# A change to a kernel

A Trainium2 kernel in raw Bass. Each change is traced through the code before it is run; then its result is given, and at the end why.

## The inputs

From the reference program:

~~~python
kernel_name = 'mk_perceiver_d1_seqx_r2_9a9650'
~~~

The reference program's inputs, by name, type and shape:

~~~text
x: float32 [16, 64, 512]
ctx_768: float32 [16, 1601, 384]
L0_xattn_ln1_g: float32 [512]
L0_xattn_ln1_b: float32 [512]
L0_xattn_ln2_g: float32 [384]
L0_xattn_ln2_b: float32 [384]
L0_xattn_Wq: float32 [512, 512]
L0_xattn_bq: float32 [512]
L0_xattn_Wk: float32 [384, 512]
L0_xattn_bk: float32 [512]
L0_xattn_Wv: float32 [384, 512]
L0_xattn_bv: float32 [512]
L0_xattn_Wo: float32 [512, 512]
L0_xattn_bo: float32 [512]
L0_attn_Wq: float32 [512, 512]
L0_attn_bq: float32 [512]
L0_attn_Wk: float32 [512, 512]
L0_attn_bk: float32 [512]
L0_attn_Wv: float32 [512, 512]
L0_attn_bv: float32 [512]
L0_attn_Wo: float32 [512, 512]
L0_attn_bo: float32 [512]
L0_attn_rel_emb: float32 [1023, 32]
L0_ffn_W1: float32 [2048, 512]
L0_ffn_b1: float32 [2048]
L0_ffn_W2: float32 [512, 2048]
L0_ffn_b2: float32 [512]
~~~

## The kernel

This version passes the check below. Parts that the changes do not touch are left out, as marked.

~~~python
from contextlib import ExitStack
import concourse.bass as bass
from concourse import mybir
F32 = mybir.dt.float32
F16 = mybir.dt.float16
BF16 = mybir.dt.bfloat16
ALU = mybir.AluOpType
ACT = mybir.ActivationFunctionType
AX = mybir.AxisListType
P = 128
def build_program(nc, A, out):
    B, L, D = A["x"].shape
    _, S, DC = A["ctx_768"].shape
    E = A["L0_xattn_Wq"].shape[1]
    ROWS = B * L
    NT = ROWS // P
    KD, KC, KE = D // P, DC // P, E // P
    FT = S // P
    TAIL = S - FT * P
    NJ = FT + 1
    NP = B // 2
    CH = 4
    NCH = (NJ + CH - 1) // CH
    NL = (NJ + 1) // 2
    LEAD = 6
    STATS_AT = [0, 2, 2, 2, 2, 2, 3]
# ... lines 27 to 33 stand in the diff
    ctx = ExitStack()
    with ctx:
        def sb(name, shape, dt=F32):
            return ctx.enter_context(nc.sbuf_tensor(name, shape, dt))
        def sem(name):
            return ctx.enter_context(nc.semaphore(name))
        bank = [ctx.enter_context(nc.psum_tensor(f"bank{i}", [P, 512], F32)) for i in range(2)]
        s_ps = ctx.enter_context(nc.psum_tensor("s_ps", [P, 2048], F32))
        scores_ps = [s_ps[:, 0:1024], s_ps[:, 1024:2048]]
        u_ps = ctx.enter_context(nc.psum_tensor("u_ps", [P, 512], F32))
# ... lines 44 to 57 stand in the diff
        vec = sb("vec", [P, NVEC])
        vec_s = sb("vec_s", [P, NVEC])
# ... lines 60 to 71 left out
        def carve(at, shape, dt=F32):
            size = 1
            for n in shape[1:]:
                size *= n
            size *= mybir.dt.size(dt)
            assert at % 4 == 0 and at + size <= AREA, (at, size)
            v = area[0:shape[0], at // 4:(at + size + 3) // 4]
            v = v if dt == F32 else v.bitcast(dt)
            if len(shape) > 2:
                letters = "abcde"[:len(shape) - 1]
                v = v.rearrange(f"p ({' '.join(letters)}) -> p {' '.join(letters)}", **{l: n for l, n in zip(letters[1:], shape[2:])})
            return v, at + (size + 3) // 4 * 4
        at = 0
        wq, at = carve(at, [P, KD, E])
        wk, at = carve(at, [P, KC, E])
        wqT, at = carve(at, [P, KE, D])
        wkT, at = carve(at, [P, KE, DC + 1])
        wqk, at = carve(at, [P, KD, DC + 1])
        xwo, _ = carve(0, [P, KE, D])
# ... lines 91 to 97 stand in the diff
        ln_ve, ln_at = carve(ln_at, [P, NT])
# ... lines 99 to 116 stand in the diff
        small, at = carve(at, [P, 80])
        DENSE_BIG = at
        WPIECE = 4 * F // 4
        wsum_raw, _ = carve(0, [P, 4, WPIECE])
        def pair(shape, dt=F32):
            nonlocal at
            v0, at = carve(at, shape, dt)
            v1, at = carve(at, shape, dt)
            return [v0, v1]
        a_sb, at = carve(at, [P, KC, ROWS])
        raw = pair([P, 2, NJ, DC])
        y, free = carve(at - 2 * NJ * DC * 4, [P, NT, D])
        padded, free = carve(free, [P, KC + KD + KE, 32])
# ... lines 130 to 132 left out
        yw, _ = carve(at - 2 * KC * CH * P * 4, [P, D])
        pb, at = carve(at, [P, NK])
# ... lines 135 to 140 left out
        mx, at = carve(at, [P, NCH])
        mone, at = carve(at, [P, 1])
        mq, at = carve(at, [P, 1])
        ebias, at = carve(at, [P, 1])
        zs, at = carve(at, [P, 3])
        zt, at = carve(at, [P, 1])
        rz, at = carve(at, [P, 2])
        pT = yT_all[:, KC, :].rearrange("p (s k) -> p s k", k=P)
        NSLOT = ROWS // P
        at = 0
        awq, at = carve(at, [P, KD, D])
        awk, at = carve(at, [P, KD, D])
        awv, at = carve(at, [P, KD, D])
        awo, at = carve(at, [P, KD, D])
        cnat, at = carve(at, [P, DC])
        assert at <= DENSE_KEPT
# ... lines 157 to 162 stand in the diff
        yT, at = carve(at, [P, KD, P])
        q2T, at = carve(at, [P, KD, P])
        k2T, at = carve(at, [P, KD, P])
# ... lines 166 to 172 stand in the diff
        ctxT, at = carve(at, [P, KD, P])
# ... lines 174 to 191 stand in the diff
        WSUM, WSCALE, WTHR, WNTHR, BMAX, FS, FINV, BEXP = 56, 28, 30, 32, 39, 40, 41, 42
        ksc = sm(48, KD)
        skew = nc.dram_tensor("skew", (P, H * REL), F32, kind="Internal").ap()
        ws, wr, ww = bank[0], bank[1], max_ps
# ... lines 196 to 202 stand in the diff
                    "xvo_taken padding_zeroed vectors_padded part_rows_ps part_rows_out").split()
        names += ("key_stats_done key_moments_done negmu_ready var_ready rstd_ready key_normed key_normed_v key_turned "
# ... lines 205 to 212 stand in the diff
        names += ("q_ps q_taken k_ps k_taken v_ps v_taken relative_ps relative_taken skew_stored skew_loaded").split()
# ... lines 214 to 222 left out
        wraw_loaded = [sem(f"wraw_loaded{i}") for i in range(4)]
# ... lines 224 to 233 stand in the diff
        PT_USES = [(k, q, g) for k in range(NP + 2) for q, g in ((k - 1, 0), (k - 2, NCH), (k - 1, 1), (k - 1, 2), (k - 1, 3))
# ... lines 235 to 250 stand in the diff
        def stat_at(u, j):
# ... lines 252 to 270 left out
        @block.sync
# ... lines 272 to 279 stand in the diff
                b = p % 2
                for u in range(2):
                    if 2 * k < FT:
                        full = ctx_in[2 * p + u, 0:FT * P, :].rearrange("(p j) d -> p j d", j=FT)
                        sp.dma_start(raw[b][:, u, 2 * k:2 * k + 2, :], full[:, 2 * k:2 * k + 2, :]).then_inc(raw_loaded[b][k], 16)
                    else:
                        sp.dma_start(raw[b][0:TAIL, u, FT, :], ctx_in[2 * p + u, FT * P:S, :]).then_inc(raw_loaded[b][k], 16)
            def load_next(p, k):
                sp.wait_ge(s["tile_weighted"], NJ * (p - 2) + min(2 * k + 2, NJ))
# ... lines 289 to 296 stand in the diff
            for k in range(NL):
                load_pair(1, k)
            def load_for_sum(i):
                if i >= 4:
                    sp.wait_ge(s["wsum_done"], 2 * (i - 3))
                src = w_piece(i)
                sp.dma_start(wsum_raw[:, i % 4, :].rearrange("p (c e) -> p c e", c=src.shape[1]), src).then_inc(wsum_loaded[i % 4], 16)
            sp.wait_ge(s["a_ready"], 2 * KC)
# ... lines 305 to 313 stand in the diff
                for k in range(NL):
                    load_next(p, k)
                    if p in (4, 5) and k in (2, 5):
                        load_for_sum(2 * p - 4 + (k - 2) // 3)
# ... lines 318 to 336 stand in the diff
                sp.dma_start(skew, gs.rearrange("p h r -> p (h r)")).then_inc(s["skew_stored"], 16)
            def skew_load(t):
                sp.wait_ge(s["skew_stored"], 16 * (t + 1))
                for v in range(2):
                    src = bass.AP(tensor=skew.tensor, offset=v * L * H * REL + L - 1, ap=[[H * REL - 1, L], [REL, H], [1, L]])
                    sp.dma_start(rsk[v * L:(v + 1) * L, :, :], src).then_inc(s["skew_loaded"], 16)
            def store(t):
                wait_alone(sp, s["out_ready"], t + 1)
                sp.dma_start(out_rows[rows(t), :], ot).then_inc(s["stored"], 16)
            def dense(t, proj, att, ffn):
# ... lines 347 to 355 stand in the diff
            sp.wait_ge(s["stored"], 16 * NT)
        @block.gpsimd
        def _(pool):
            pool.memset(ones_f[:, :], 1.0).then_inc(s["consts_ready"], 1)
            pool.memset(minus_half[:, :], -0.5).then_inc(s["consts_ready"], 1)
            pool.wait_ge(s["consts_ready"], 2)
            pool.affine_select(out=ident_f[:, :], in_=ones_f[:, :], compare_op=ALU.is_equal, fill=0.0, base=0,
                               pattern=[[-1, P]], channel_multiplier=1).then_inc(s["ident_ready"], 1)
# ... lines 364 to 368 left out
            def rstd(p, g):
                b, n = p % 2, 4 if g < NB - 1 else 2
                sl = slice(4 * g, 4 * g + n)
                pool.wait_ge(s["var_ready"], NB * p + g + 1)
                pool.tensor_tensor(rs[b][:, sl], ve[b][:, sl], minus_half[:, 0:n], ALU.pow).then_inc(s["rstd_ready"], 1)
                pool.wait_ge(s["negmu_ready"], NB * p + g + 1)
                pool.wait_ge(s["rstd_ready"], NB * p + g + 1)
            def norm(p, j, u):
# ... lines 377 to 384 stand in the diff
                    pool.wait_ge(s["xvo_taken"], WO_OUT + XVO_ROW)
# ... lines 386 to 403 left out
            def dense(t, proj, att, ffn):
                if proj:
                    pw(VE1, RS1, t, "ln1_var", "ln1_rstd")
                if att:
                    pool.wait_ge(s["ln2_var"], t)
                    pool.tensor_tensor(ln2_r[:, t - 1:t], sm(VE2), minus_half[:, 0:1], ALU.pow).then_inc(s["ln2_rstd"], 1)
                if ffn:
                    pool.wait_ge(s["att_out_taken"], t - LF + 1)
                    at_least(pool, s["out_ready"], t - LF)
                    pool.tensor_tensor(xb2, tile(t - LF), fb2, ALU.add).then_inc(s["residual2_ready"], 1)
# ... lines 414 to 442 stand in the diff
                    act.wait_ge(s["xT_ready"], t + 1)
                    act.copy(yT_all[:, :, t * P:(t + 1) * P], xb3[t % 3][:, :].rearrange("p (c r) -> p c r", c=KD)).then_inc(s["yT_out"], 1)
            def xvo_out(i, src):
                act.wait_ge(s["xvo_ps"], i + 1)
# ... lines 447 to 454 stand in the diff
                else:
# ... lines 456 to 462 stand in the diff
            def magnitude(i, half):
                if half == 0:
                    act.wait_ge(wsum_loaded[i % 4], 16 * (i // 4 + 1))
                part = wsum_raw[:, i % 4, half * WPIECE // 2:(half + 1) * WPIECE // 2]
                act.activation(part, part, ACT.Abs, bias=0.0, scale=1.0, accum_out=sm(WSUM + 2 * i + half)).then_inc(s["wsum_done"], 1)
# ... lines 468 to 477 left out
            def exps(q, part):
                act.wait_ge(s["exp_bias_ready"], q + 1)
                src, sl = ((s_ps[:, 0:CH * P], slice(0, CH * P)), (max_ps[:, 0:TAIL], slice(FT * P, NK)),
# ... lines 481 to 487 left out
                at_least(act, s["tile_weighted"], before)
# ... lines 489 to 538 left out
            def k_out(t):
# ... lines 540 to 542 left out
                for m in range(KD):
                    act.activation(k2T[:, m, :], ww[:, m * P:(m + 1) * P], ACT.Identity, bias=ksc[:, m:m + 1],
                                   scale=DH ** -0.5).then_inc(s["k_taken"], 1)
            def g_out(t):
                act.wait_ge(s["relative_ps"], t + 1)
                at_least(act, s["skew_stored"], 16 * t)
                for h in (2, 3, 0, 1):
                    act.copy(gs[:, KD * h:KD * (h + 1), :].rearrange("p a b -> p (a b)"), hbank[h]).then_inc(s["relative_taken"], 1)
            def z_out(t):
# ... lines 552 to 612 stand in the diff
            ins.then_inc(s["part_rows_ps"], 1)
# ... lines 614 to 616 left out
            def sum_parts(dst, i, m, n):
                pe.wait_ge(s["part_rows_out"], i + 1)
                for e in range(n):
                    ins = pe.matmul(dst[:, e:e + 1], part_rows[0:m, i, e * P:(e + 1) * P], ones_f[0:m, 0:1], start=True, stop=True)
# ... lines 621 to 626 stand in the diff
                    ins = pe.matmul(tb[c][:, 0:DC + 1], wqT[:, e, c * P:(c + 1) * P], wkT[:, e, :], start=(e == 0), stop=(e == KE - 1))
                ins.then_inc(s["query_weights_ps"], 1)
# ... lines 629 to 644 left out
            def fold(h, m, dst):
                if m == 0:
                    pe.wait_ge(s["yT_out"], NT // 2 * (h + 1))
                    pe.wait_ge(s["query_weights_out"], OUT_C)
                for c in range(KD):
                    ins = pe.matmul(dst[:, :], wqk[:, c, m * P:(m + 1) * P], yT_all[:, c, h * 512:(h + 1) * 512], start=(c == 0), stop=(c == KD - 1))
# ... lines 651 to 663 stand in the diff
                    for e in range(KE):
                        ins = pe.matmul(dst[:, :], wvT[:, e, m * P:(m + 1) * P], xwo[:, e, :], start=(e == 0), stop=(e == KE - 1))
# ... lines 666 to 669 left out
            def extra(j):
                kind, i = EXTRA[j]
                dst = (u_ps, max_ps)[j % 2]
# ... lines 673 to 709 left out
            def scores(p, ch):
# ... lines 711 to 738 left out
            def weighted(q, j):
# ... lines 740 to 742 left out
                if j % CH == 0:
                    pe.wait_ge(s["pt_taken"], PT_COUNT[q, j // CH] + 1)
                for u in range(2):
                    ins = pe.matmul(u_ps[u * L:(u + 1) * L, 0:DC], pT[0:m, j % NSLOT, u * L:(u + 1) * L], raw[b][0:m, u, j, :],
                                    start=(j == 0), stop=(j == NJ - 1))
# ... lines 748 to 763 stand in the diff
                pe.wait_ge(s["context_scaled"], r + 1)
# ... lines 765 to 767 left out
            for p in range(NP + 2):
                q, r = p - 1, p - 2
                for b in range(NB):
# ... lines 771 to 793 left out
                    if p < NP and b == NB - 1:
# ... lines 795 to 811 stand in the diff
                    ins = pe.matmul(ws[:, :], cT[:, c, rows(t)], xwvo[:, c, :], start=(c == 0), stop=(c == KC - 1))
                ins.then_inc(s["xattn_ps"], 1)
            def att_scores(t):
                pe.wait_ge(s["k_taken"], KD * (t + 1))
                pe.wait_ge(s["q_taken"], KD * (t + 1))
                at_least(pe, s["values_taken"], t)
                at_least(pe, s["probs_taken"], 2 * t)
                for c in range(KD):
                    for v in range(2):
                        for h in range(HC):
# ... lines 822 to 836 left out
            def att_turn(t):
# ... lines 838 to 843 left out
            def y_turn(t):
                pe.wait_ge(s["y_ready"], t + 1)
                for c in range(KD):
                    ins = pe.transpose(ws[:, c * P:(c + 1) * P], yn[:, c * P:(c + 1) * P], ident_f[:, :])
                ins.then_inc(s["y_turned"], 1)
# ... lines 849 to 855 stand in the diff
                for f in range(KF // 4 * quarters[0], KF // 4 * (quarters[-1] + 1)):
# ... lines 857 to 860 left out
            def att_values(t):
# ... lines 862 to 879 left out
            def att_o(t):
                pe.wait_ge(s["values_taken"], t + 1)
                for c in range(KD):
                    ins = pe.matmul(ws[:, :], ctxT[:, c, :], awo[:, c, :], start=(c == 0), stop=(c == KD - 1))
# ... lines 884 to 889 stand in the diff
                    for h in range(HC):
                        ins = pe.matmul(hbank[h][:, c * REL:(c + 1) * REL], q2T[h * DH:(h + 1) * DH, c, :], relT[h * DH:(h + 1) * DH, :],
                                        start=True, stop=True)
                ins.then_inc(s["relative_ps"], 1)
            def values(t):
# ... lines 895 to 906 left out
                ins.then_inc(s["z_turned"], 1)
# ... lines 908 to 960 stand in the diff
            def stats(w):
                p, j = w // NJ, w % NJ
                b, m = p % 2, P if j < FT else TAIL
                if w == 0:
                    dve.wait_ge(s["padding_set"], 2)
# ... lines 966 to 973 left out
                if j % 2 or j == NJ - 1:
                    g = j // 2
                    sl = slice(4 * g, 4 * g + (4 if g < NB - 1 else 2))
# ... lines 977 to 989 stand in the diff
                src = (x_sb, y)[i]
                half = range(NT // 2 * h, NT // 2 * (h + 1))
# ... lines 992 to 1002 left out
            def row_norm(i, h):
                src = (x_sb, y)[i]
# ... lines 1005 to 1020 left out
                dve.tensor_scalar(a_sb[:, c, h * 512:(h + 1) * 512], src[:, :], u_const[:, c:c + 1], cols("xattn_ln2_g", c), ALU.add,
                                  ALU.mult).then_inc(s["a_ready"], 1)
# ... lines 1023 to 1056 left out
            def context(r):
                dve.wait_ge(s["tile_weighted"], NJ * (r + 1))
                dve.wait_ge(s["reciprocal_ready"], r + 1)
                at_least(dve, s["pt_turned"], PT_COUNT[r - 1, NCH] + 1 if r >= 1 else 0)
                dve.tensor_scalar(cnat, u_ps[:, 0:DC], rz[:, r % 2:r % 2 + 1], None, ALU.mult).then_inc(s["context_scaled"], 1)
            chain = [0]
            def link(ins):
                chain[0] += 1
# ... lines 1065 to 1072 stand in the diff
                dve.tensor_reduce(small[0:1, 45:46], max_ps[0:1, 2 * P:3 * P], AX.X, ALU.max).then_inc(s["b1_max_step"], 1)
                dve.wait_ge(s["b1_max_step"], 2)
                dve.tensor_scalar(ksc[:, :], vec[:, VEC["attn_bk"][0]:VEC["attn_bk"][0] + KD], DH ** -0.5, None, ALU.mult).then_inc(s["b1_step"], 1)
                link(dve.tensor_scalar(sm(WTHR, 2), sm(WSCALE, 2), 1.0 / (F * D), 1e-8, ALU.mult, ALU.max))
                dve.tensor_scalar(sm(WNTHR, 2), sm(WTHR, 2), -0.5, None, ALU.mult).then_inc(s["wthr_ready"], 1)
                dve.wait_ge(s["wthr_ready"], 1)
# ... lines 1079 to 1090 stand in the diff
                for b in range(NB):
# ... lines 1092 to 1107 left out
                    if 0 <= r and b == 1:
# ... lines 1109 to 1126 stand in the diff
                dve.bn_stats(sm(stat, 6), src).then_inc(s[a], 1)
                wait_alone(dve, s[a], t + 1)
                dve.bn_aggr(sm(mvc, 2), sm(stat, 6)).then_inc(s[b], 1)
                dve.wait_ge(s[b], t + 1)
                dve.tensor_scalar(sm(vec_), sm(mvc + 1), EPS, None, ALU.add).then_inc(s[c_], 1)
# ... lines 1132 to 1199 left out
            def result(t):
# ... lines 1201 to 1203 left out
                dve.scalar_tensor_tensor(out=ot, in0=u_ps[:, :], scalar=sm(FINV), in1=xb2, op0=ALU.mult, op1=ALU.add).then_inc(s["out_ready"], 1)
            def dense(t, proj, att, ffn):
                if ffn:
                    z_low(t - LF)
# ... lines 1208 to 1233 stand in the diff
                    z_norm(t + 1 - LF)
# ... lines 1235 to 1237 left out
def kernel(**inputs):
    import numpy as _np
# ... lines 1240 to 1248 stand in the diff
    out = nc.dram_tensor("out_dram", inputs["x"].shape, _mybir.dt.float32, kind="ExternalOutput").ap()
    build_program(nc, args, out)
    return _run(nc, [arrays], core_ids=[0]).results[0]["out_dram"]
~~~

## The check

Each version is built for the chip and then run in the instruction-level simulator with its race detector on. The run must end, and the outputs must be finite and agree with the reference within bounds. A version can fail by a data race, a semaphore race, a deadlock, NaN or inf, wrong values, a read of memory that it has not written, or a refusal by the build. The simulator fills memory that was never written with NaN and refuses most reads of bytes that still belong to an earlier tile.

## Change 1, to the kernel above

~~~diff
--- before.py
+++ after.py
@@ -27,7 +27,7 @@
     NB = (NJ + 1) // 2
     NK = FT * P + TAIL
     WARM = 20
-    LF = 8
+    LF = 2
     SMALL_AT = 6
     SCALE = float(E) ** -0.5
     EPS = 1e-5
@@ -44,14 +44,13 @@
         max_ps = ctx.enter_context(nc.psum_tensor("max_ps", [P, 512], F32))
         ones_f = sb("ones_f", [P, P])
         ident_f = sb("ident_f", [P, P])
-        ident_h = sb("ident_h", [P, P], F16)
         minus_half = sb("minus_half", [P, 16])
         x_sb = sb("x_sb", [P, NT, D])
         VEC = {}
         rows = 0
         for key, n in (("xattn_ln1_g", KD), ("xattn_ln1_b", KD), ("xattn_bq", KE), ("xattn_bk", KE),
                        ("xattn_ln2_g", KC), ("xattn_ln2_b", KC), ("xattn_bv", KE), ("attn_bq", KD),
-                       ("attn_bk", KD), ("ffn_b1", A["L0_ffn_b1"].shape[0] // P)):
+                       ("attn_bk", KD), ("ffn_b1", A["L0_ffn_W1_turned"].shape[1] // P)):
             VEC[key] = (rows, n)
             rows += n
         NVEC = rows
@@ -91,7 +90,6 @@
         xwv, _ = carve(KD * E * 4, [P, KC, E])
         wvT, _ = carve((KD + KC) * E * 4, [P, KE, DC])
         DENSE_KEPT = at
-        vec_rows, _ = carve(at, [NVEC, P])
         xwvo, at = carve(at, [P, KC, D])
         ln_st, ln_at = carve(at, [P, NT, 6])
         ln_mv, ln_at = carve(ln_at, [P, NT, 2])
@@ -99,18 +97,16 @@
         ln_r, ln_at = carve(ln_at, [P, NT])
         abv, _ = carve(at, [P, D])
         xvo_bias, at = carve(at, [P, D])
-        F = A["L0_ffn_b1"].shape[0]
+        F = A["L0_ffn_W1_turned"].shape[1]
         KF = F // P
-        H = D // A["L0_attn_rel_emb"].shape[1]
+        H = D // A["L0_attn_rel_emb_turned"].shape[0]
         DH = D // H
         HC = P // DH
         HP = H // 2
         REL = 2 * L
-        MAXP = (A["L0_attn_rel_emb"].shape[0] + 1) // 2
+        MAXP = (A["L0_attn_rel_emb_turned"].shape[1] + 1) // 2
         rows16, _ = carve(at, [P, 5, H])
-        rel_rows, at = carve(at, [REL, HC, DH])
         relT, at = carve(at, [P, REL])
-        anti_f, at = carve(at, [P, P])
         xbo, at = carve(at, [P, D])
         abo, at = carve(at, [P, D])
         fb2, at = carve(at, [P, D])
@@ -157,6 +153,7 @@
         at = DENSE_BIG
         w1T, at = carve(at, [P, KD, F], F16)
         w2T, at = carve(at, [P, KF, D], F16)
+        wraw = pair([P, WPIECE])
         ln2_mv, at = carve(at, [P, NT, 2])
         ln2_r, at = carve(at, [P, NT])
         yn, at = carve(at, [P, D])
@@ -166,7 +163,6 @@
         v2, at = carve(at, [P, 2, D // 2])
         gs, at = carve(at, [P, H, REL])
         rsk, at = carve(at, [P, H, L])
-        early_wraw = [carve(at + i * WPIECE * 4, [P, WPIECE])[0] for i in range(2)]
         ssb, at = carve(at, [P, H, L])
         psb, at = carve(at, [P, H, L])
         ptT, at = carve(at, [P, HP, P])
@@ -174,18 +170,14 @@
         zn, at = carve(at, [P, D])
         zh, at = carve(at, [P, KD, P], F16)
         zl, at = carve(at, [P, KD, P], F16)
-        wneg, _ = carve(at, [P, WPIECE], F16)
-        wter = [carve(at + (i + 1) * WPIECE * 2, [P, WPIECE], F16)[0] for i in range(3)]
+        xb2, at = carve(at, [P, D])
+        xc, at = carve(at, [P, D])
+        wraw += [carve(at + i * WPIECE * 4, [P, WPIECE])[0] for i in range(2)]
         gf, at = carve(at, [P, KF, P])
         gh, at = carve(at, [P, KF, P], F16)
         gl, at = carve(at, [P, KF, P], F16)
-        xb2, at = carve(at, [P, D])
-        ot, at = carve(at, [P, D])
-        xc, at = carve(at, [P, D])
-        wraw = [None, None]
-        for i in range(2):
-            wraw[i], at = carve(at, [P, WPIECE])
-        wraw += early_wraw
+        ot, _ = carve(at, [P, D])
+        wneg, at = carve(at, [P, WPIECE], F16)
         def sm(a, n=1):
             return small[:, a:a + n]
         STAT1, MV1, VE1, RS1, STAT2, MV2, VE2, RS2 = 0, 6, 8, 9, 10, 16, 18, 19
@@ -196,7 +188,7 @@
         hbank = [s_ps[:, 512 * i:512 * (i + 1)] for i in range(HC)]
         gbank = [scores_ps[1][:, 0:512], scores_ps[1][:, 512:1024]]
         names = []
-        names += ("consts_ready ident_ready padding_set vec_loaded vec_turned vec_ready wq_loaded "
+        names += ("consts_ready ident_ready padding_set vec_loaded vec_ready wq_loaded wqT_loaded wkT_loaded "
                     "wk_loaded xvo_loaded").split()
         names += ("ln_stat ln_aggr ln_var ln_rstd ln_done xT_ready yT_out").split()
         names += ("query_weights_ps query_weights_out crow_ps cq_products cq_sums cq_ready folded_ps a_ready xvo_ps "
@@ -205,8 +197,8 @@
                     "turned_copied").split()
         names += ("chunk_scored chunk_max pair_max max_shifted exp_bias_ready exp_done sums_added reciprocal_ready "
                     "pt_turned pt_taken tile_weighted context_scaled").split()
-        names += ("dense_loaded rows_loaded abv_loaded zeros_done anti_ready small_ps b1_step b1_max_step "
-                    "small_step small_done wsum_done wthr_ready neg_done ternary_done turned_w_ps turned_w_taken "
+        names += ("dense_loaded rows_loaded abv_loaded zeros_done small_ps b1_step b1_max_step "
+                    "small_step wsum_done wthr_ready neg_done ternary_done "
                     "x_biased").split()
         names += ("xattn_ps xattn_taken residual_ready ln1_stats ln1_moments ln1_var ln1_rstd "
                     "y_ready y_turned yT_taken").split()
@@ -224,10 +216,10 @@
         ctx_in = A["ctx_768"]
         tb = [s_ps[:, 512 * i:512 * (i + 1)] for i in range(4)]
         xb3 = [bank[0], bank[1], max_ps]
-        OUT_S = 3 * KE
+        OUT_S = KE
         OUT_T = OUT_S + KE
         OUT_C = OUT_T + KD + 2
-        XVO_TURNED, XVO_ROW = KE, KE + KC + 1
+        XVO_TURNED, XVO_ROW = 0, KC + 1
         WO_OUT = KE
         EXTRA = {j: ("fold", j) for j in range(KC)}
         EXTRA |= {KC + i: ("xvo", i) for i in range(XVO_ROW + 1)}
@@ -235,16 +227,13 @@
                    if 0 <= q < NP]
         PT_COUNT = {(q, g): i for i, (k, q, g) in enumerate(PT_USES)}
         FBANK = [wr, ww, wr, ww]
-        TURN_AT = [{"q": [0], "k": [1], "relative": [2, 3], "values": [4, 5], "att_o": [6, 7]},
-                   {}, {"scores": [8], "xattn_o": [9], "y_turn": [10], "q": [11],
-                             "att_values": [12, 13], "att_o": [14, 15]}]
-        W_BUF = [2, 3, 0, 1, 0, 1, 0, 1]
-        W_BEFORE = {4: 2, 5: 3, 6: 4, 7: 5}
+        W_BUF = [0, 1, 2, 3, 0, 1, 0, 1]
+        W_AFTER = {4: 0, 5: 1, 6: 4, 7: 5}
         NW = 8
         def w_piece(i):
             if i < NW // 2:
-                return A["L0_ffn_W1"].rearrange("(c p) e -> p c e", p=P)[:, 4 * i:4 * i + 4, :]
-            return A["L0_ffn_W2"].rearrange("(c p) e -> p c e", p=P)[:, i - 4:i - 3, :]
+                return A["L0_ffn_W1_turned"].rearrange("(c p) e -> p c e", p=P)[:, i:i + 1, :]
+            return A["L0_ffn_W2_turned"].rearrange("(c p) e -> p c e", p=P)[:, 4 * i - 16:4 * i - 12, :]
         def at_least(eng, semaphore, value):
             if not (isinstance(value, int) and value <= 0):
                 eng.wait_ge(semaphore, value)
@@ -272,8 +261,9 @@
         def _(sp):
             sp.dma_start(wk[:, :, :], A["L0_xattn_Wk"].rearrange("(c p) e -> p c e", p=P)).then_inc(s["wk_loaded"], 16)
             sp.dma_start(wq[:, :, :], A["L0_xattn_Wq"].rearrange("(c p) e -> p c e", p=P)).then_inc(s["wq_loaded"], 16)
-            for key, (r, n) in VEC.items():
-                sp.dma_start(vec_rows[r:r + n, :], A["L0_" + key].rearrange("(c p) -> c p", p=P)).then_inc(s["vec_loaded"], 16)
+            sp.dma_start(vec[:, :], A["columns"]).then_inc(s["vec_loaded"], 16)
+            sp.dma_start(wkT[:, :, 0:DC], A["L0_xattn_Wk_turned"].rearrange("(c p) d -> p c d", p=P)).then_inc(s["wkT_loaded"], 16)
+            sp.dma_start(wqT[:, :, :], A["L0_xattn_Wq_turned"].rearrange("(c p) d -> p c d", p=P)).then_inc(s["wqT_loaded"], 16)
             for t in range(NT):
                 sp.dma_start(x_sb[:, t, :], A["x"].rearrange("b l d -> (b l) d")[t * P:(t + 1) * P, :]).then_inc(x_loaded[t // (NT // 2)], 16)
             def load_pair(p, k):
@@ -289,8 +279,9 @@
                 load_pair(p, k)
             for k in range(NL):
                 load_pair(0, k)
-            sp.wait_ge(s["query_weights_ps"], 2 * KE + KD + 4)
+            sp.wait_ge(s["query_weights_ps"], KD + 4)
             sp.dma_start(xwv, A["L0_xattn_Wv"].rearrange("(c p) e -> p c e", p=P)).then_inc(s["xvo_loaded"], 16)
+            sp.dma_start(wvT, A["L0_xattn_Wv_turned"].rearrange("(c p) d -> p c d", p=P)).then_inc(s["xvo_loaded"], 16)
             sp.dma_start(xwo, A["L0_xattn_Wo"].rearrange("(c p) e -> p c e", p=P)).then_inc(s["xvo_loaded"], 16)
             sp.wait_ge(s["xT_ready"], NT)
             sp.wait_ge(s["cq_sums"], NT)
@@ -305,9 +296,9 @@
             sp.wait_ge(s["xvo_ps"], XVO_ROW + 1)
             for i in range(4):
                 load_for_sum(i)
-            first_rel = MAXP - 1 - L
+            first_rel = MAXP - L
             for h in range(HC):
-                sp.dma_start(rel_rows[:, h, :], A["L0_attn_rel_emb"][first_rel:first_rel + REL, :]).then_inc(s["rows_loaded"], 16)
+                sp.dma_start(relT[h * DH:(h + 1) * DH, :], A["L0_attn_rel_emb_turned"][:, first_rel:first_rel + REL]).then_inc(s["rows_loaded"], 16)
             for dst, key in ((xbo, "xattn_bo"), (abo, "attn_bo"), (fb2, "ffn_b2")):
                 sp.dma_start(dst, A["L0_" + key].partition_broadcast(P)).then_inc(s["rows_loaded"], 16)
             for p in range(2, NP):
@@ -318,19 +309,24 @@
             sp.wait_ge(s["wsum_done"], 2 * NW)
             for dst, key in ((awq, "attn_Wq"), (awk, "attn_Wk"), (awv, "attn_Wv"), (awo, "attn_Wo")):
                 sp.dma_start(dst, A["L0_" + key].rearrange("(c p) e -> p c e", p=P)).then_inc(s["dense_loaded"], 16)
-            sp.wait_ge(s["pt_taken"], len(PT_USES))
             def load_w(i):
-                if i in W_BEFORE:
-                    sp.wait_ge(s["ternary_done"], W_BEFORE[i] + 1)
+                if i in W_AFTER:
+                    sp.wait_ge(s["ternary_done"], W_AFTER[i] + 1)
                 src = w_piece(i)
                 sp.dma_start(wraw[W_BUF[i]].rearrange("p (c e) -> p c e", c=src.shape[1]), src).then_inc(wraw_loaded[W_BUF[i]], 16)
-            for i in range(4):
-                load_w(i)
+            sp.wait_ge(s["tile_weighted"], NJ * (NP - 1))
+            load_w(0)
+            load_w(1)
+            sp.wait_ge(s["chunk_scored"], NCH * NP)
+            load_w(2)
+            load_w(3)
             sp.wait_ge(s["x_biased"], 1)
             for o in range(2):
                 half = A["L0_attn_bv"].rearrange("(c o n) -> o c n", o=2, n=P)[o]
                 sp.dma_start(abv[o * L:(o + 1) * L, 0:D // 2].rearrange("p (c n) -> p c n", n=P),
                              half.partition_broadcast(L)).then_inc(s["abv_loaded"], 16)
+            load_w(4)
+            load_w(5)
             def skew_store(t):
                 at_least(sp, s["radd_done"], t)
                 sp.wait_ge(s["relative_taken"], HC * (t + 1))
@@ -347,9 +343,9 @@
                 if proj:
                     skew_store(t)
                     skew_load(t)
-                if t < 2:
-                    for i in range(4 + 2 * t, 6 + 2 * t):
-                        load_w(i)
+                if t == 0:
+                    load_w(6)
+                    load_w(7)
                 if ffn:
                     store(t - LF)
             run_dense(sp, dense)
@@ -377,8 +373,6 @@
                 b, i, m = p % 2, stat_at(u, j), P if j < FT else TAIL
                 pool.tensor_scalar(raw[b][0:m, u, j, :], raw[b][0:m, u, j, :], negmu[b][0:m, i:i + 1], rs[b][0:m, i:i + 1],
                                    ALU.add, ALU.mult).then_inc(s["key_normed"], 1)
-            pool.affine_select(out=anti_f[:, :], in_=ones_f[:, :], compare_op=ALU.is_equal, fill=0.0, base=-(P - 1),
-                               pattern=[[1, P]], channel_multiplier=1).then_inc(s["anti_ready"], 1)
             def with_bias(p):
                 if p == 2:
                     pool.wait_ge(s["rows_loaded"], 16 * (HC + 3))
@@ -414,29 +408,21 @@
             run_dense(pool, dense)
         @block.scalar
         def _(act):
-            act.wait_ge(s["ident_ready"], 1)
-            act.copy(ident_h[:, :], ident_f[:, :]).then_inc(s["ident_ready"], 1)
-            for e in range(KE):
-                act.wait_ge(s["query_weights_ps"], e + 1)
-                act.copy(wkT[:, e, 0:DC], tb[e][:, 0:DC]).then_inc(s["query_weights_out"], 1)
-            for e in range(KE):
-                act.wait_ge(s["query_weights_ps"], KE + e + 1)
-                act.copy(wqT[:, e, :], tb[e]).then_inc(s["query_weights_out"], 1)
             def row_parts(i):
                 act.wait_ge(s["part_rows_ps"], i + 1)
                 src, m, n = ((u_ps, KC * 32, E), (max_ps, P, E), (u_ps, P, DC + 1))[i]
                 act.copy(part_rows[0:m, i, 0:n], src[0:m, 0:n]).then_inc(s["part_rows_out"], 1)
-            act.wait_ge(s["vec_ready"], 2)
+            act.wait_ge(s["vec_ready"], 1)
             row_parts(0)
             row_parts(1)
-            act.wait_ge(s["query_weights_ps"], 2 * KE + 1)
+            act.wait_ge(s["query_weights_ps"], 1)
             for e in range(KE):
                 act.activation(wkT[:, e, DC:DC + 1], bank[0][:, e:e + 1], ACT.Identity, bias=col("xattn_bk", e), scale=1.0).then_inc(s["query_weights_out"], 1)
-            act.wait_ge(s["query_weights_ps"], 2 * KE + 2)
+            act.wait_ge(s["query_weights_ps"], 2)
             for e in range(KE):
                 act.activation(padded[:, KC + KD + e, 0:1], bank[1][:, e:e + 1], ACT.Identity, bias=col("xattn_bq", e), scale=1.0).then_inc(s["query_weights_out"], 1)
             for c in range(KD):
-                act.wait_ge(s["query_weights_ps"], 2 * KE + 3 + c)
+                act.wait_ge(s["query_weights_ps"], 3 + c)
                 act.activation(wqk[:, c, :], tb[c][:, 0:DC + 1], ACT.Identity, bias=0.0, scale=col("xattn_ln1_g", c)).then_inc(s["query_weights_out"], 1)
             def rows_out(h):
                 for t in range(NT // 2 * h, NT // 2 * (h + 1)):
@@ -447,8 +433,6 @@
                 if i == 0:
                     for e in range(KE):
                         act.activation(sv_vec[:, e:e + 1], src[:, e:e + 1], ACT.Identity, bias=col("xattn_bv", e), scale=1.0).then_inc(s["xvo_taken"], 1)
-                elif i <= XVO_TURNED:
-                    act.copy(wvT[:, i - 1, :], src[:, 0:DC]).then_inc(s["xvo_taken"], 1)
                 elif i < XVO_ROW:
                     m = i - XVO_TURNED - 1
                     act.activation(xwvo[:, m, :], src[:, :], ACT.Identity, bias=0.0, scale=col("xattn_ln2_g", m)).then_inc(s["xvo_taken"], 1)
@@ -456,7 +440,7 @@
                     act.copy(xvo_bias, src[:, :]).then_inc(s["xvo_taken"], 1)
             row_parts(2)
             rows_out(0)
-            act.wait_ge(s["query_weights_ps"], 2 * KE + KD + 4)
+            act.wait_ge(s["query_weights_ps"], KD + 4)
             act.copy(u_const[:, :], u_ps[:, 8:8 + KC]).then_inc(s["query_weights_out"], 1)
             act.copy(c_const[:, :], u_ps[:, 16:17]).then_inc(s["query_weights_out"], 1)
             rows_out(1)
@@ -552,61 +536,30 @@
                 act.wait_ge(s["z_turned"], t + 1)
                 at_least(act, s["hidden_ps"], 4 * t)
                 act.copy(zh.rearrange("p a b -> p (a b)"), ww[:, :]).then_inc(s["z_high_ready"], 1)
-            def turned_out(t, place):
-                if t >= len(TURN_AT):
-                    return
-                for g in TURN_AT[t].get(place, []):
-                    act.wait_ge(s["turned_w_ps"], g + 1)
-                    i, half = g // 2, g % 2
-                    src = u_ps[:, :].bitcast(F16)
-                    if i < NW // 2:
-                        act.copy(w1T[:, 2 * half:2 * half + 2, 4 * i * P:4 * (i + 1) * P], src.rearrange("p (o f) -> p o f", o=2)).then_inc(s["turned_w_taken"], 1)
-                    else:
-                        act.copy(w2T[:, 8 * half:8 * half + 8, (i - 4) * P:(i - 3) * P], src.rearrange("p (f o) -> p f o", f=8)).then_inc(s["turned_w_taken"], 1)
             def dense(t, proj, att, ffn):
-                turned_out(t, "scores")
-                turned_out(t, "xattn_o")
                 if ffn:
                     z_out(t - LF)
                     gelus(t - LF, range(3))
                 if proj:
                     yT_out(t)
-                turned_out(t, "y_turn")
                 if ffn:
                     gelus(t - LF, [3])
                 if att:
                     row_exp(t - 1)
                 if proj:
                     q_out(t)
-                    turned_out(t, "q")
                     k_out(t)
-                    turned_out(t, "k")
                     g_out(t)
-                turned_out(t, "relative")
                 if att:
                     pt_out(t - 1)
-                for place in ("att_turn", "values", "att_values", "att_o"):
-                    turned_out(t, place)
             run_dense(act, dense)
         @block.tensor
         def _(pe):
-            pe.wait_ge(s["ident_ready"], 2)
+            pe.wait_ge(s["ident_ready"], 1)
             for i in range(WARM):
                 pe.transpose(u_ps[:, i % 4 * P:(i % 4 + 1) * P], ident_f[:, :], ident_f[:, :])
             pe.wait_ge(s["wk_loaded"], 16)
-            for e in range(KE):
-                for c in range(KC):
-                    ins = pe.transpose(tb[e][:, c * P:(c + 1) * P], wk[:, c, e * P:(e + 1) * P], ident_f[:, :])
-                ins.then_inc(s["query_weights_ps"], 1)
             pe.wait_ge(s["wq_loaded"], 16)
-            for e in range(KE):
-                pe.wait_ge(s["query_weights_out"], e + 1)
-                for c in range(KD):
-                    ins = pe.transpose(tb[e][:, c * P:(c + 1) * P], wq[:, c, e * P:(e + 1) * P], ident_f[:, :])
-                ins.then_inc(s["query_weights_ps"], 1)
-            pe.wait_ge(s["vec_loaded"], 16 * len(VEC))
-            pe.transpose(max_ps[:, 0:NVEC], vec_rows[:, :], ident_f[0:NVEC, 0:NVEC]).then_inc(s["vec_turned"], 1)
-            pe.wait_ge(s["vec_ready"], 2)
             pe.wait_ge(s["vectors_padded"], 2)
             for c in range(KC):
                 ins = pe.matmul(u_ps[32 * c:32 * (c + 1), 0:E], padded[:, c, :], wk[:, c, :], start=True, stop=True)
@@ -621,6 +574,8 @@
                 ins.then_inc(s["query_weights_ps"], 1)
             sum_parts(bank[0], 0, KC * 32, KE)
             sum_parts(bank[1], 1, P, KE)
+            pe.wait_ge(s["wkT_loaded"], 16)
+            pe.wait_ge(s["wqT_loaded"], 16)
             pe.wait_ge(s["query_weights_out"], OUT_S)
             for c in range(KD):
                 for e in range(KE):
@@ -651,13 +606,10 @@
                 ins.then_inc(s["folded_ps"], 1)
             def xvo(i, dst):
                 if i == 0:
-                    pe.wait_ge(s["xvo_loaded"], 32)
+                    pe.wait_ge(s["xvo_loaded"], 48)
                     for e in range(KE):
                         for c in range(KC):
                             ins = pe.matmul(dst[:, e:e + 1], xwv[:, c, e * P:(e + 1) * P], col("xattn_ln2_b", c), start=(c == 0), stop=(c == KC - 1))
-                elif i <= XVO_TURNED:
-                    for c in range(KC):
-                        ins = pe.transpose(dst[:, c * P:(c + 1) * P], xwv[:, c, (i - 1) * P:i * P], ident_f[:, :])
                 elif i < XVO_ROW:
                     m = i - XVO_TURNED - 1
                     pe.wait_ge(s["xvo_taken"], WO_OUT + XVO_TURNED)
@@ -748,16 +700,12 @@
                 ins.then_inc(s["tile_weighted"], 1)
             def small_sums(q):
                 pe.wait_ge(s["pt_taken"], PT_COUNT[q, 1] + 1)
-                pe.wait_ge(s["anti_ready"], 1)
-                pe.wait_ge(s["rows_loaded"], 16 * (HC + 3))
-                pe.matmul(max_ps[:, 0:REL], rel_rows.rearrange("r h d -> r (h d)"), anti_f[:, :], start=True, stop=True).then_inc(s["small_ps"], 1)
                 pe.wait_ge(s["wsum_done"], 2 * NW)
                 pe.matmul(max_ps[:, REL:REL + 2 * NW], ones_f[:, :], sm(WSUM, 2 * NW), start=True, stop=True).then_inc(s["small_ps"], 1)
                 pe.wait_ge(s["b1_step"], 1)
                 pe.transpose(max_ps[0:1, 2 * P:3 * P], sm(BMAX), ident_f[:, :]).then_inc(s["small_ps"], 1)
             def spread_b1():
                 pe.wait_ge(s["b1_step"], 2)
-                pe.wait_ge(s["small_done"], 1)
                 pe.matmul(max_ps[:, 3 * P:3 * P + 2], ones_f[0:1, :], small[0:1, 44:46], start=True, stop=True).then_inc(s["small_ps"], 1)
             def turn_context(r):
                 pe.wait_ge(s["pt_taken"], PT_COUNT[r, NCH])
@@ -795,17 +743,6 @@
                         scores(p, NCH - 1)
             pe.wait_ge(s["pt_taken"], len(PT_USES))
             pe.wait_ge(s["dense_loaded"], 16 * 4)
-            def turn_w(t, place):
-                if t >= len(TURN_AT):
-                    return
-                for g in TURN_AT[t].get(place, []):
-                    i, half = g // 2, g % 2
-                    pe.wait_ge(s["ternary_done"], i + 1)
-                    at_least(pe, s["turned_w_taken"], g)
-                    for b in range(8):
-                        at = (b % 4) * D + (2 * half + b // 4) * P if i < NW // 2 else (8 * half + b) * P
-                        ins = pe.transpose(u_ps[:, b * P // 2:(b + 1) * P // 2].bitcast(F16), wter[i % 3][:, at:at + P], ident_h[:, :])
-                    ins.then_inc(s["turned_w_ps"], 1)
             def xattn_o(t):
                 at_least(pe, s["att_out_taken"], t - 1)
                 for c in range(KC):
@@ -849,7 +786,7 @@
             def ffn_out(t, quarters):
                 half = quarters[0] // 2
                 if t == 0:
-                    pe.wait_ge(s["turned_w_taken"], 2 * NW)
+                    pe.wait_ge(s["ternary_done"], NW)
                 pe.wait_ge(s["gelu_low_ready%d" % half], t + 1)
                 if quarters[0] == 0:
                     at_least(pe, s["out_ready"], t)
@@ -884,6 +821,8 @@
                 ins.then_inc(s["att_out_ps"], 1)
             def relative(t):
                 pe.wait_ge(s["q_taken"], KD * (t + 1))
+                if t == 0:
+                    pe.wait_ge(s["rows_loaded"], 16 * (HC + 3))
                 at_least(pe, s["clip_done"], t)
                 at_least(pe, s["probs_taken"], 2 * (t - 1))
                 for c in range(KD):
@@ -908,53 +847,43 @@
             def dense(t, proj, att, ffn):
                 if att:
                     att_scores(t - 1)
-                turn_w(t, "scores")
                 if ffn:
                     z_turn(t - LF)
                 if proj:
                     xattn_o(t)
-                turn_w(t, "xattn_o")
                 if ffn:
                     if t == LF:
-                        pe.wait_ge(s["turned_w_taken"], NW)
+                        pe.wait_ge(s["ternary_done"], NW // 2)
                     ffn_in(t - LF, range(3))
                 if proj:
                     pe.wait_ge(s["xattn_taken"], t + 1)
                     y_turn(t)
-                turn_w(t, "y_turn")
                 if ffn:
                     ffn_in(t - LF, [3])
                 if proj:
                     at_least(pe, s["v_taken"], t)
                     q_or_k(t, wr, awq, "q_ps", ffn)
-                    turn_w(t, "q")
                     q_or_k(t, ww, awk, "k_ps", ffn)
-                    turn_w(t, "k")
                 if ffn:
                     ffn_out(t - LF, [0, 1])
                 if proj and not ffn:
                     values(t)
                 if proj:
                     relative(t)
-                turn_w(t, "relative")
                 if att:
                     if proj:
                         pe.wait_ge(s["relative_taken"], HC * t + 2)
                     att_turn(t - 1)
-                turn_w(t, "att_turn")
                 if proj and ffn:
                     values(t)
-                turn_w(t, "values")
                 if att:
                     att_values(t - 1)
-                turn_w(t, "att_values")
                 if ffn:
                     ffn_out(t - LF, [2])
                 if att:
                     att_o(t - 1)
                 if ffn:
                     ffn_out(t - LF, [3])
-                turn_w(t, "att_o")
             run_dense(pe, dense)
         @block.vector
         def _(dve):
@@ -977,13 +906,12 @@
                     dve.wait_ge(s["key_moments_done"], 2 * (w + 1))
                     dve.tensor_scalar(ve[b][:, sl], mv[b][:, sl, 1], EPS, None, ALU.add).then_inc(s["var_ready"], 1)
                     dve.tensor_scalar(negmu[b][:, sl], mv[b][:, sl, 0], -1.0, None, ALU.mult).then_inc(s["negmu_ready"], 1)
-            dve.wait_ge(s["vec_turned"], 1)
-            dve.tensor_copy(vec[:, :], max_ps[:, 0:NVEC]).then_inc(s["vec_ready"], 1)
-            dve.tensor_scalar(vec_s[:, :], max_ps[:, 0:NVEC], SCALE, None, ALU.mult).then_inc(s["vec_ready"], 1)
+            dve.wait_ge(s["vec_loaded"], 16)
+            dve.tensor_scalar(vec_s[:, :], vec[:, :], SCALE, None, ALU.mult).then_inc(s["vec_ready"], 1)
             dve.wait_ge(s["padding_zeroed"], 1)
             for at, key in ((0, "xattn_ln2_b"), (KC, "xattn_ln1_b")):
                 row, n = VEC[key]
-                dve.tensor_copy(padded[:, at:at + n, 0], max_ps[:, row:row + n]).then_inc(s["vectors_padded"], 1)
+                dve.tensor_copy(padded[:, at:at + n, 0], vec[:, row:row + n]).then_inc(s["vectors_padded"], 1)
             for u in range(2):
                 dve.memset(mv[u][:, :, :], 1.0).then_inc(s["padding_set"], 1)
             def row_stats(i, h):
@@ -1065,8 +993,7 @@
                 ins.then_inc(s["small_step"], 1)
                 dve.wait_ge(s["small_step"], chain[0])
             def small_values():
-                dve.wait_ge(s["small_ps"], 3)
-                dve.tensor_copy(relT, max_ps[:, 0:REL]).then_inc(s["small_done"], 1)
+                dve.wait_ge(s["small_ps"], 2)
                 for w in range(2):
                     link(dve.tensor_reduce(sm(WSCALE + w), max_ps[:, REL + NW * w:REL + NW * (w + 1)], AX.X, ALU.add))
                 dve.tensor_reduce(small[0:1, 44:45], max_ps[0:1, 2 * P:3 * P], AX.X, ALU.max).then_inc(s["b1_max_step"], 1)
@@ -1079,12 +1006,21 @@
                 dve.tensor_scalar(sm(WTHR, 2), sm(WTHR, 2), 0.5, None, ALU.mult).then_inc(s["wthr_ready"], 1)
             def scale_of_hidden():
                 INT = mybir.dt.int32
-                dve.wait_ge(s["small_ps"], 4)
+                dve.wait_ge(s["small_ps"], 3)
                 link(dve.tensor_scalar(sm(BEXP), max_ps[:, 3 * P:3 * P + 1], float(D), None, ALU.add))
                 link(dve.tensor_scalar(sm(BEXP).bitcast(INT), sm(BEXP).bitcast(INT), 0x7F800000, None, ALU.bitwise_and))
                 link(dve.tensor_scalar(sm(FS).bitcast(INT), sm(BEXP).bitcast(INT), -1.0, float((127 + 14 + 127) << 23), ALU.mult, ALU.add))
                 link(dve.tensor_scalar(sm(FINV).bitcast(INT), sm(BEXP).bitcast(INT), 1.0, float(-(14 << 23)), ALU.mult, ALU.add))
             dve.tensor_reduce(sm(BMAX), vec[:, VEC["ffn_b1"][0]:VEC["ffn_b1"][0] + KF], AX.X, ALU.max, apply_absolute_value=True).then_inc(s["b1_step"], 1)
+            def ternary(i):
+                dve.wait_ge(s["wthr_ready"], 2)
+                dve.wait_ge(wraw_loaded[W_BUF[i]], 16 * (W_BUF[:i + 1].count(W_BUF[i])))
+                at_least(dve, s["ternary_done"], i)
+                dve.tensor_scalar(wneg, wraw[W_BUF[i]], sm(WNTHR + i // 4), None, ALU.is_lt).then_inc(s["neg_done"], 1)
+                dve.wait_ge(s["neg_done"], i + 1)
+                dst = w1T[:, i, :] if i < NW // 2 else w2T[:, 4 * i - 16:4 * i - 12, :].rearrange("p c e -> p (c e)")
+                dve.scalar_tensor_tensor(out=dst, in0=wraw[W_BUF[i]], scalar=sm(WTHR + i // 4), in1=wneg, op0=ALU.is_gt,
+                                         op1=ALU.subtract).then_inc(s["ternary_done"], 1)
             own_norm(0, 0)
             for p in range(NP + 2):
                 q, r = p - 1, p - 2
@@ -1109,18 +1045,11 @@
                         context(r)
                     if 0 <= q < NP and b == 2:
                         reciprocal(q)
+                    if p == NP and b >= NB - 2:
+                        ternary(b - NB + 2)
                     pn, g = (p, b + 1) if b < NB - 1 else (p + 1, 0)
                     if pn < NP and g < NB - 1:
                         own_norm(pn, g)
-            def ternary(i):
-                dve.wait_ge(s["wthr_ready"], 2)
-                dve.wait_ge(wraw_loaded[W_BUF[i]], 16 * (W_BUF[:i + 1].count(W_BUF[i])))
-                at_least(dve, s["ternary_done"], i)
-                dve.tensor_scalar(wneg, wraw[W_BUF[i]], sm(WNTHR + i // 4), None, ALU.is_lt).then_inc(s["neg_done"], 1)
-                dve.wait_ge(s["neg_done"], i + 1)
-                at_least(dve, s["turned_w_ps"], 2 * (i - 2))
-                dve.scalar_tensor_tensor(out=wter[i % 3], in0=wraw[W_BUF[i]], scalar=sm(WTHR + i // 4), in1=wneg, op0=ALU.is_gt,
-                                         op1=ALU.subtract).then_inc(s["ternary_done"], 1)
             dve.wait_ge(s["pt_taken"], len(PT_USES))
             def layer_norm(t, src, dst, stat, mvc, vec_, rsc, names):
                 a, b, c_, d_, e_ = names
@@ -1208,26 +1137,26 @@
                 if proj:
                     x1(t)
                 if t == 0:
-                    ternary(0)
+                    ternary(2)
                 if att:
                     softmax_a(t - 1)
-                if t < 3:
-                    ternary((1, 4, 6)[t])
+                if t < 2:
+                    ternary((3, 6)[t])
                 if ffn:
                     gelu_parts(t - LF, 0)
                     gelu_parts(t - LF, 1)
                 if att:
                     softmax_b(t - 1)
                     ctx_out(t - 1)
-                if t in (1, 2):
-                    ternary(2 * t + 3)
+                if t == 1:
+                    ternary(7)
                 if t == 0:
                     dve.wait_ge(s["abv_loaded"], 32)
                 if proj:
                     v_out(t)
                 if t == 0:
-                    ternary(2)
-                    ternary(3)
+                    ternary(4)
+                    ternary(5)
                 if att:
                     x2(t - 1)
                 if 0 <= t + 1 - LF < NT:
@@ -1240,9 +1169,20 @@
     import concourse.bacc as _bacc
     from concourse import mybir as _mybir
     from concourse.bass_utils import run_bass_kernel_spmd as _run
+    def turned(a):
+        return _np.ascontiguousarray(_np.asarray(a).T)
+    given = {name: _np.asarray(a) for name, a in inputs.items()}
+    laid = {name: given[name] for name in ("x", "ctx_768", "L0_xattn_Wq", "L0_xattn_Wk", "L0_xattn_Wv", "L0_xattn_Wo", "L0_xattn_bo",
+                                           "L0_attn_Wq", "L0_attn_Wk", "L0_attn_Wv", "L0_attn_Wo", "L0_attn_bv", "L0_attn_bo", "L0_ffn_b2")}
+    for name in ("L0_xattn_Wq", "L0_xattn_Wk", "L0_xattn_Wv", "L0_ffn_W1", "L0_ffn_W2"):
+        laid[name + "_turned"] = turned(given[name])
+    laid["L0_attn_rel_emb_turned"] = turned(given["L0_attn_rel_emb"][::-1])
+    laid["columns"] = turned(_np.concatenate([given["L0_" + name].reshape(-1, P) for name in
+                                              ("xattn_ln1_g", "xattn_ln1_b", "xattn_bq", "xattn_bk", "xattn_ln2_g", "xattn_ln2_b",
+                                               "xattn_bv", "attn_bq", "attn_bk", "ffn_b1")]))
     nc = _bacc.Bacc("TRN2", target_bir_lowering=False, num_devices=1)
     arrays, args = {}, {}
-    for name, a in inputs.items():
+    for name, a in laid.items():
         a = _np.ascontiguousarray(a)
         arrays[f"in_{name}_dram"] = a
         args[name] = nc.dram_tensor(f"in_{name}_dram", a.shape, _mybir.dt.from_np(a.dtype), kind="ExternalInput").ap()
~~~

### Trace

1. Hunks in order.
 - LF goes from 8 to 2.
 - ident_h goes; shapes come from turned arrays.
 - vec_rows, rel_rows and anti_f go.
 - `wraw` becomes a pair after w2T plus two views over gf/gh/gl; ot and wneg share a start.
 - Semaphores are dropped; wqT_loaded and wkT_loaded are added.
 - OUT_S, XVO_TURNED, W_BUF, W_AFTER and w_piece change.
 - SP loads vec, wkT, wqT, wvT and relT directly and loads ternary pieces earlier.
 - ACT and PE lose their transposes and `turn_w`.
 - DVE's `ternary` writes w1T/w2T and starts in the pair loop.
 - The host lays out the arrays.

2. Sizes. D=512 fills a bank, so KD=4. `ROWS` is two halves of 512, so NT=8. With HC=4 and DH=32, H=16, and REL=2L=128. W1 pieces are 2048 wide, so F=2048 and KF=16. STATS_AT and the last group's width suggest NJ=13, NP=8, NCH=4. DC+1 must fit 512, so KC is at most 3; 3 is taken below.

3. vec. "columns" concatenates ln1_g, ln1_b, bq, bk, ln2_g, ln2_b, bv, attn_bq, attn_bk, ffn_b1, which is the VEC order, then turns it to [P, NVEC]. One DMA raises vec_loaded to 16 and DVE waits 16. vec_ready now has one increment, from the vec_s write, and ACT waits 1. PE reads vec in `xvo` after `vectors_padded` 2, which DVE raises after its vec_loaded wait. That chain holds.

4. Do query_weights counts still meet? `sum_parts` gives 1 and 2, the products give 3+c up to 6, and two more reach KD+4=8. ACT waits 1, 2, 3+c and KD+4. On the other side OUT_S=KE matches the KE bias activations into wkT's last column. The dropped 2*KE offsets were exactly the removed steps.

5. wkT and wqT. The DMA fills `wkT[:, :, 0:DC]` from Wk_turned [E, DC], while ACT fills column DC, so the bytes are disjoint. PE waits wkT_loaded, wqT_loaded and OUT_S before the products. The tb banks have no earlier user now.

6. wvT lies at (KD+KC)*E*4, which is where wqT starts, and KE*DC is smaller than KE*D. Could the DMA overwrite wqT while it is read? SP waits `query_weights_ps` KD+4, past every product. `xvo_loaded` 48 is three DMAs, the full total. With XVO_TURNED=0, item 0 gives KE increments, items 1..KC give one each and the row gives one: KE+KC+1 equals Pool's `WO_OUT + XVO_ROW`. The dst-reuse waits in `extra` are left out.

7. relT. Formerly anti_f put row p in column 127-p, so column r held emb[MAXP-1-L+127-r] = emb[MAXP-2+L-r]. The reversed table gives rev[MAXP-L+r] = emb[2·MAXP-2-MAXP+L-r], the same row. Four relT DMAs and three others make 7·16, and `relative` waits `16 * (HC + 3)` at t=0. rows16 shares relT's start as it shared rel_rows' start; no printed line uses it.

8. small_ps. The increments are now 1 (sums), 2 (transpose), 3 (spread), and DVE waits 2 and 3. Dropping small_done: can the spread matmul hit max_ps while DVE reads that bank? The Trainium skill's PSUM page says two engines on one bank and quadrant collide even at other columns. PE waits b1_step 2, whose increment follows DVE's `b1_max_step` 2 and the linked reductions, so all earlier max_ps reads are complete. Columns 0:REL are no longer read.

9. Layout relative to DENSE_BIG. w1T is 0..16384, w2T up to 32768, wraw[0] up to 40960, wraw[1] up to 49152. Adding ln2, yn, yT, q2T, k2T, v2, gs, rsk, ssb, psb, ptT, ctxT, zn, zh and zl gives 90208; xb2 and xc reach 94304. wraw[2] ends at 102496, wraw[3] at 110688, and ot/wneg run from 110688 to 114784.
 The pair-loop layout: a_sb 0..12288, raw[0] up to 52224, raw[1] up to 92160, then whatever lines 130-132 carve.

10. Early pieces 0 and 1. Both land in raw[0]. `tile_weighted` NJ*(NP-1)=91 means pairs 0..6 are weighted; pair 6 was the last in raw[0], pair 7 is in raw[1]. Free.

11. Pieces 2 and 3 land at 94304..110688, before every exp or transpose of pair 7 need be over. Is pb there? `yw` is carved at `at - 2*KC*CH*P*4`, just as y is at `at - 2*NJ*DC*4`, which is one half of the raw pair. That reads as a pair of [P, 2, KC, CH*P] buffers, one slot per u, 12288 each, spanning 92160..116736. pb then begins at 116736, past wneg too. A pair half that size would put pb under wraw[3]. The carving lines are left out, so this placement is not proved. With turned keys there, `chunk_scored` NCH*NP is exactly their last read.

12. ternary(0) and ternary(1) run at p==NP, b=5 and 6, writing w1T 0..8192 over a_sb. Has the last score read a_sb? `reciprocal(q)` with q=7 at b==2 depends on pair 7's exps, hence on all its chunks. Ordered. Their loads need only tile_weighted 91, reached in PE's p=8 pass at b=1, so DVE cannot hold up its own supply.

13. Buffer reuse. W_BUF gives loads 4, 5, 6, 7 to buffers 0, 1, 0, 1, after ternary_done 1, 2, 5, 6, that is after pieces 0, 1, 4, 5. Counts: piece 4 waits 32, piece 6 waits 48. Cycle check: SP issues abv before load_w(4); skew 0 goes out before load_w(6), which waits ternary(4) at DVE t=0 after v_out(0); ternary(6) comes at t=1. No loop.

14. Values. W1_turned piece i is [P,1,2048] into `w1T[:, i, :]`; W2_turned pieces are four 512-wide chunks into w2T 0:4 .. 12:16. The sums still cover four pieces per weight. The operand shapes agree, all in SBUF.

15. Aliases. gf/gh/gl sit on wraw[2] and wraw[3]; PE waits ternary_done 4 before `ffn_in`, so gelu output follows pieces 2 and 3. ot sits on wneg; `result` follows `ffn_out`, which waits ternary_done 8.

16. LF=2 overlaps proj with ffn. z_norm(t-1) follows x2(t-1) in DVE's pass. gbank is s_ps banks 2 and 3, rewritten by `relative` after `q_taken`, which ACT raises after gelus [3]. att_turn waits `HC * t + 2`, and g_out empties banks 2 and 3 first. The printed branches `proj and ffn` order values later. Several bank waits (z_turn, ffn_in, values) are left out.

17. Weighing: every printed count and ordering closes. The riskiest new access is the load of pieces 2 and 3 over the pair-loop buffers, closed by `sp.wait_ge(s["chunk_scored"], NCH * NP)` given the placement of step 11. A race there or in the overlapped dense passes is the remaining risk. The forecast is a pass.

Verdict before the run: it passes the check (chance of passing: 77 in 100).

### Result

The version failed with a data race.

~~~text
PsumBankConflict: PSUM bank conflict (core 0): Activation READ(s_ps) and the earlier PE WRITE(s_ps) both use PSUM bank 4, partitions 0-31, and nothing orders them: the earlier instruction is PE instruction #1384 and engine Activation is only synchronized with PE instructions through #1373.
Prior Instruction I-4014 :  PE Matmult out=[dt.float32@s_ps_set+1088:[[2048, 64], [1, 64]]] in=[dt.float32@area_set+2876272:[[44528, 32], [1, 64]], dt.float32@area_set+2875760:[[44528, 32], [1, 64]]] start_tensor_calc=True stop_tensor_calc=True tile_size=(32, 64) tile_position=(64, 0) 
Current Instruction I-1581 : ACT TensorCopy wait:S[relative_ps]>=1 out=[dt.float32@area_set+28400:[[44528, 128], [1, 512]]] in=[dt.float32@s_ps_set+1024:[[2048, 128], [1, 512]]]  update:S[relative_taken]++1
~~~

## Trying a fix

ACT's I-1581, waiting `relative_ps` 1, is `g_out(0)` reading `s_ps` columns 1024:1536, `hbank[2]`. PE's I-4014 writes 64 columns from 1088 with K=32 at tile row 64: head 2 of `att_scores(0)`, opening pass 1. It waits `k_taken` and `q_taken`, but ACT raises both before `g_out(0)`. Formerly, `turn_w` in pass 0 waited `turned_w_taken` 4 for group 4, and ACT gave that after `g_out(0)`; deleting those calls exposed the gap. In later passes `att_turn` waits `HC * t + 2`, but that covers only banks 2 and 3; the other two likely rest on `pt_out`. The repair must put all HC copies before the scores. A wait inside `att_scores` does so for every tile.

~~~diff
--- before.py
+++ after.py
@@ -750,4 +750,5 @@
                 ins.then_inc(s["xattn_ps"], 1)
             def att_scores(t):
+                pe.wait_ge(s["relative_taken"], HC * (t + 1))
                 pe.wait_ge(s["k_taken"], KD * (t + 1))
                 pe.wait_ge(s["q_taken"], KD * (t + 1))
~~~

`g_out(t)` raises `relative_taken` HC times, so HC * (t + 1) follows its last bank read. It needs `relative_ps` t+1, already issued in the previous pass, and the earlier skew store, so no cycle forms. Increments of the next tile follow `relative(t + 1)`, which PE issues after this wait. The remaining risk is a second fault in the passes where LF=2 overlaps projection with the feed-forward part, since several bank waits there are left out. Chance of passing: 72 in 100.

The patched version failed with a data race.

~~~text
RaceCondition: Single-core race (core 0)
READ(area) without proper synchronization with prior op WRITE(area) which is DVE instruction #781, but this READ is only synchronized with DVE instructions through #778.
Prior Instruction I-8057 : DVE TensorReduce wait:S[rowexp_done]>=1 out=[dt.float32@area_set+10776:[[44528, 128], [1, 16]]] in=[dt.float32@area_set+31472:[[44528, 128], [64, 16], [1, 64]]] op=AluOpType.add axis=AxisListType.X  update:S[rowsum_done]++1
Current Instruction I-4100 :  PE Matmult wait:S[clip_done]>=1 out=[dt.float32@s_ps_set:[[2048, 128], [1, 128]]] in=[dt.float32@area_set+10760:[[44528, 32], [1, 128]], dt.float32@area_set+25840:[[44528, 32], [1, 128]]] start_tensor_calc=True stop_tensor_calc=True tile_size=(32, 128) tile_position=(0, 0) 
~~~

### A second try, on top of the first

The bank conflict is gone, and a second fault that it hid now shows. PE's I-4100 is `relative(1)`: it reads 128 elements from 10760, which is `relT`, with `q2T` at 25840. DVE's I-8057 writes 16 row sums at 10776, one row of 16 past 10760, hence row 1 of `rows16`, [P, 5, H]. `rows16, _ = carve(at, [P, 5, H])` reserves nothing. Formerly the next carve was `rel_rows`, 128 words, used up before the softmax; the change removed it, so the 80 words now lie on `relT`, which every tile reads. A wait could cure the race but not the overwritten embeddings. `rows16` needs bytes of its own; advancing `at` gives them. The printed pair `ot` and `wneg` also shares bytes, but is ordered by `ternary_done`.

~~~diff
--- before.py
+++ after.py
@@ -106,5 +106,5 @@
         REL = 2 * L
         MAXP = (A["L0_attn_rel_emb_turned"].shape[1] + 1) // 2
-        rows16, _ = carve(at, [P, 5, H])
+        rows16, at = carve(at, [P, 5, H])
         relT, at = carve(at, [P, REL])
         xbo, at = carve(at, [P, D])
~~~

`relT` starts 320 bytes later, and everything from `DENSE_BIG` on moves alike, so the overlays there keep their relation. Removing `rel_rows` and `anti_f` had freed 1024 bytes, so the pair loop still fits. `DENSE_BIG` becomes 50336, and `wneg` ends near 165120, below 178112. No count changes. The run stopped in pass 1, so the overlapped passes from t=2 are still untested and carry the remaining risk. Chance of passing: 77 in 100.

The patched version passed the check.

The run passes with both lines, so it confirms them together; the wait alone failed, the `rows16` line alone was not run, and a chip did not run either. The patch cures both faults. The wait gives up only the freedom to start a tile's scores before its last relative copy, which was the fault at t=0; `rows16` gives up 320 of the 1024 freed bytes. The overlapped passes held, and no printed line needs another repair.

## Why change 1 failed

Two rules decide the case. By the Trainium skill's PSUM page, different engines must be kept apart by bank and quadrant, whatever their columns. At t=0 `k_taken` and `q_taken` count work that ACT does before its relative copies. The first protection before the change was the wait for `turned_w_taken` 3 by group 3 in `turn_w(0, "relative")`, since ACT raises that count with its copy of group 2, which came after `g_out(0)`.

The second rule is one of lifetimes: a view carved without advancing `at` may share bytes only with data whose time of use does not overlap its own, with the one's last use ordered before the other's first write. `rel_rows` had been such data, read once in `small_sums`; `relT` is read for every tile.

A chip would be harmed (not run): the page says that the hardware does not arbitrate and that colliding reads return wrong data, a matmul landing first overwrites relative products not yet copied, and the softmax rows overwrite embeddings that later tiles need.

The trace in hindsight. No step visited the handover from `relative(0)` to `att_scores(0)`. Step 1 recorded that PE and ACT lose `turn_w`, but no step listed the waits that left with it. Step 16 came nearest: "att_turn waits `HC * t + 2`, and g_out empties banks 2 and 3 first". That wait stands under `if att:` and `if proj:`, so it first runs at t=1, after `att_scores(0)` has been issued; and of that pass's own four copies it counts only two. The step looked at the overlap made by LF=2 and did not look at pass 0.

Step 17's "every printed count and ordering closes" was therefore false. Reading PE from pass 0 into pass 1 would have shown it: the waits in `att_scores` name `k_taken`, `q_taken`, `values_taken` and `probs_taken`, and none of these stands for the end of `g_out(0)`.

Step 7 had the second fault in view and let it go with "as it shared rel_rows' start". The only printed read of `rel_rows` was in `small_sums`, while `relative` reads `relT` in every pass, so the shared start was not the same case as before. Its "no printed line uses it" was a reason to ask when the left-out lines write `rows16`, not a reason to pass on. The second run showed that write, and the patched version gives the view its own bytes.

The sums of steps 9 and 10 and the counts of steps 4, 6 and 13 recount correctly; the patched version moves everything from `DENSE_BIG` on by 320 bytes.

To carry over. When a change deletes interleaved work from two engines' queues, list each deleted wait and what it ordered by position, then check that every PSUM bank the neighbours share still has an ordering between one engine's last access, read or write, and the other engine's next, in the first pass too. When it deletes a buffer, check what every view at that address now overlaps, and how long the new neighbour lives.
